# A change to a kernel

A Trainium2 kernel in Tile for eight cores. Each change is traced through the code before it is run; then its result is given, and at the end why.

## The inputs

From the reference program:

~~~python
kernel_name = 'mk_flamingo_gated_d1_seqx_r4_343800'
~~~

The reference program's inputs, by name, type and shape, before any split over the cores:

~~~text
x: bfloat16 [4, 1024, 256]
ctx_1024: bfloat16 [4, 77, 256]
g_xattn: bfloat16 [1]
g_ffn: bfloat16 [1]
L0_xattn_Wq: bfloat16 [256, 256]
L0_xattn_Wk: bfloat16 [256, 256]
L0_xattn_Wv: bfloat16 [256, 256]
L0_xattn_Wo: bfloat16 [256, 256]
L0_xattn_bq: bfloat16 [256]
L0_xattn_bk: bfloat16 [256]
L0_xattn_bv: bfloat16 [256]
L0_xattn_bo: bfloat16 [256]
L0_ffn_Wg: bfloat16 [256, 8]
L0_ffn_W1: bfloat16 [8, 256, 512]
L0_ffn_W2: bfloat16 [8, 512, 256]
~~~

## The kernel

This version passes the check below.

~~~python
from concourse import bass, mybir
import concourse.tile as tile
from concourse.libnrt import PhysicalAddress, get_dma_mask_from_physical, logical_to_physical_core_id
F32 = mybir.dt.float32
BF = mybir.dt.bfloat16
ACT = mybir.ActivationFunctionType
ALU = mybir.AluOpType
AX = mybir.AxisListType
D = 256
NH = 16
C = 77
E = 8
H = 512
NT = 4
TA = 116
def input_shard_spec():
    return {
        "x": (("core_a", "core_b"), "hbm", None),
        "ctx_1024": (("core_a", "core_b"), None, None),
    }
def kernel(tc, ins, outs):
    nc = tc.nc
    V, S, G, T, SP = nc.vector, nc.scalar, nc.gpsimd, nc.tensor, nc.sync
    out = outs[0]
    with (
        tc.sbuf_pool(name="const", bufs=1) as cp,
        tc.sbuf_pool(name="attn", bufs=NT) as ap,
        tc.sbuf_pool(name="moe", bufs=4) as mp_,
        tc.tile_pool(name="dram", bufs=NT, space=bass.MemoryType.DRAM) as dp,
        tc.psum_pool(name="psA", bufs=2) as psA,
        tc.psum_pool(name="psB", bufs=2) as psB,
        tc.psum_pool(name="psH", bufs=3) as psH,
        tc.psum_pool(name="psY", bufs=1) as psY,
    ):
        xv = ins["x"][0].rearrange("(p i) d -> p i d", i=NT)
        xin = cp.tile([128, NT, D], BF, name="xin")
        ctx = cp.tile([128, D], BF, name="ctx")
        wq = cp.tile([128, 2, 288], BF, name="wq")
        wk = cp.tile([128, 2, 288], BF, name="wk")
        wv = cp.tile([128, 2, D], BF, name="wv")
        wo = cp.tile([128, 2, D], BF, name="wo")
        wg = cp.tile([128, 2, E], BF, name="wg")
        rows = cp.tile([1, 3, 288], BF, name="rows")
        gin = cp.tile([128, 2], BF, name="gin")
        bob = cp.tile([128, D], BF, name="bob")
        def kpd(nm):
            return ins[nm].rearrange("(k p) d -> p k d", p=128)
        def row(nm):
            return ins[nm].rearrange("(o d) -> o d", o=1)
        SP.dma_start(out=xin[:, 0], in_=xv[:, 0])
        S.dma_start(out=ctx[:C, :], in_=ins["ctx_1024"][0])
        SP.dma_start(out=wk[:, :, 0:D], in_=kpd("L0_xattn_Wk"))
        S.dma_start(out=rows[:, 1, 0:D], in_=row("L0_xattn_bk"))
        SP.dma_start(out=wq[:, :, 0:D], in_=kpd("L0_xattn_Wq"))
        S.dma_start(out=rows[:, 0, 0:D], in_=row("L0_xattn_bq"))
        S.preload_act_table_set("natural_log_exp_and_others")
        SP.dma_start(out=xin[:, 1:NT], in_=xv[:, 1:NT])
        SP.dma_start(out=rows[:, 2, 0:D], in_=row("L0_xattn_bv"))
        SP.dma_start(out=wo[:], in_=kpd("L0_xattn_Wo"))
        SP.dma_start(out=wg[:], in_=kpd("L0_ffn_Wg"))
        w1 = []
        w2 = []
        for e in range(E):
            a = cp.tile([128, 2, H], BF, name=f"w1_{e}")
            SP.dma_start(out=a[:], in_=ins["L0_ffn_W1"][e].rearrange("(k p) h -> p k h", p=128))
            b = cp.tile([128, 4, D], BF, name=f"w2_{e}")
            SP.dma_start(out=b[:], in_=ins["L0_ffn_W2"][e].rearrange("(k p) d -> p k d", p=128))
            w1.append(a)
            w2.append(b)
        ident = cp.tile([128, 128], BF, name="ident")
        V.memset(ident[:], 1.0)
        G.affine_select(ident[:], ident[:], pattern=[[-1, 128]], compare_op=ALU.is_equal, fill=0.0, base=0, channel_multiplier=1)
        maskk = cp.tile([128, 6], F32, name="maskk")
        V.memset(maskk[:], 0.25)
        G.affine_select(maskk[:], maskk[:], pattern=[[-16, 6]], compare_op=ALU.is_ge, fill=0.0, base=0, channel_multiplier=1)
        G.affine_select(maskk[:], maskk[:], pattern=[[16, 6]], compare_op=ALU.is_ge, fill=0.0, base=15, channel_multiplier=-1)
        kbd = cp.tile([128, 3, 464], BF, name="kbd")
        V.memset(kbd[96:128], -1.0)
        V.memset(kbd[:, :, 462:464], 0.0)
        G.dma_start(out=wv[:], in_=kpd("L0_xattn_Wv"))
        for g in range(3):
            G.affine_select(
                kbd[96:102, g, 0:462].rearrange("p (h c) -> p h c", c=C), kbd[96:102, g, 0:462].rearrange("p (h c) -> p h c", c=C),
                pattern=[[-1, 6], [0, C]], compare_op=ALU.is_equal, fill=0.0, base=0, channel_multiplier=1,
            )
        ma = cp.tile([128, 2], F32, name="ma")
        mb = cp.tile([128, 2], F32, name="mb")
        for t, lo, hi in ((ma, C, TA), (mb, 2 * C - TA, 3 * C - TA)):
            V.memset(t[:], 1.0)
            G.affine_select(t[:, 0:1], t[:, 0:1], pattern=[[0, 1]], compare_op=ALU.is_ge, fill=0.0, base=lo - 1, channel_multiplier=-1)
            G.affine_select(t[:, 1:2], t[:, 1:2], pattern=[[0, 1]], compare_op=ALU.is_ge, fill=0.0, base=-lo, channel_multiplier=1)
            G.affine_select(t[:, 1:2], t[:, 1:2], pattern=[[0, 1]], compare_op=ALU.is_ge, fill=0.0, base=hi - 1, channel_multiplier=-1)
        G.dma_start(out=bob[:], in_=row("L0_xattn_bo").broadcast_to([128, D]))
        G.dma_start(out=gin[:, 0:1], in_=row("g_xattn").broadcast_to([128, 1]))
        G.dma_start(out=gin[:, 1:2], in_=row("g_ffn").broadcast_to([128, 1]))
        V.memset(wk[:, :, D:288], 0.0)
        V.memset(wq[:, :, D:288], 0.0)
        V.memset(rows[:, :, D:288], 0.0)
        ones1 = cp.tile([1, 128], BF, name="ones1")
        V.memset(ones1[:], 1.0)
        epst = cp.tile([128, 1], F32, name="epst")
        V.memset(epst[:], 1e-5)
        mpad = cp.tile([128, NT, 3, 102], BF, name="mpad")
        V.memset(mpad[:], 0.0)
        iot8 = cp.tile([128, E], F32, name="iot8")
        G.iota(iot8[:], pattern=[[1, E]], base=0, channel_multiplier=0, allow_small_or_imprecise_dtypes=True)
        qt = cp.tile([128, 3, 512], BF, name="qt")
        is0 = SP.partition_id() == 0
        cps = psB.tile([128, 2, 128], BF, name="cps", tag="b")
        for k in range(2):
            T.transpose(cps[:, k, 0:C], ctx[:C, k * 128:(k + 1) * 128], ident[:C, :C])
        ctxt = cp.tile([128, 2, 3, C], BF, name="ctxt")
        V.tensor_copy(ctxt[:, 0], cps[:, 0, 0:C].unsqueeze(1).broadcast_to([128, 3, C]))
        V.tensor_copy(ctxt[:, 1], cps[:, 1, 0:C].unsqueeze(1).broadcast_to([128, 3, C]))
        kps = psA.tile([128, 3, C], F32, name="kps", tag="a")
        bqc = psB.tile([128, 3], F32, name="bqc", tag="b")
        for g in range(3):
            for k in range(2):
                T.matmul(kps[0:96, g, :], lhsT=wk[:, k, 96 * g:96 * g + 96], rhs=ctxt[:, k, 0, :], start=k == 0, stop=False)
            T.matmul(kps[0:96, g, :], lhsT=rows[:, 1, 96 * g:96 * g + 96], rhs=ones1[:, 0:C], start=False, stop=True)
            T.matmul(bqc[0:96, g:g + 1], lhsT=rows[:, 0, 96 * g:96 * g + 96], rhs=ones1[:, 0:1], start=True, stop=True)
        bq = cp.tile([128, 3], F32, name="bq")
        S.copy(bq[0:96], bqc[0:96])
        for g in range(3):
            V.tensor_tensor(
                kbd[0:96, g, 0:462].rearrange("p (h c) -> p h c", c=C),
                kps[0:96, g].unsqueeze(1).broadcast_to([96, 6, C]),
                maskk[0:96].unsqueeze(2).broadcast_to([96, 6, C]),
                op=ALU.mult,
            )
        va = cp.tile([128, 5, 2, 17], BF, name="va")
        vbb = cp.tile([128, 5, 2, 17], BF, name="vbb")
        vc = cp.tile([128, 17], BF, name="vc")
        def values():
            for t, off, n, m, h0 in ((va, 0, TA, ma, 0), (vbb, TA, 3 * C - TA, mb, 1)):
                G.memset(t[:], 0.0)
                ps = psA.tile([128, D], F32, name="vps", tag="a")
                for k in range(2):
                    T.matmul(ps[0:n], lhsT=ctxt[:, k].rearrange("p r c -> p (r c)")[:, off:off + n], rhs=wv[:, k], start=k == 0, stop=False)
                T.matmul(ps[0:n], lhsT=ones1[:, 0:n], rhs=rows[:, 2, 0:D], start=False, stop=True)
                for hl in range(2):
                    src = ps[0:n, 0:240].rearrange("p (j h x) -> p j h x", h=3, x=16)[:, :, h0 + hl, :]
                    S.activation(t[0:n, :, hl, 0:16], src, ACT.Copy, scale=m[0:n, hl:hl + 1])
                G.tensor_copy(t[:, :, :, 16], m[:].unsqueeze(1).broadcast_to([128, 5, 2]))
                if h0 == 0:
                    G.memset(vc[:], 0.0)
                    S.activation(vc[0:n, 0:16], ps[0:n, 240:256], ACT.Copy, scale=m[0:n, 0:1])
                    G.tensor_copy(vc[:, 16:17], m[:, 0:1])
        tg = cp.tile([128, 2], F32, name="tg")
        tga, tgf = tg[:, 0:1], tg[:, 1:2]
        xb = cp.tile([128, NT, D], F32, name="xb")
        def gates():
            G.tensor_scalar(tg[:], gin[:], 2.0, 80.0, op0=ALU.mult, op1=ALU.min)
            S.activation(tg[:], tg[:], ACT.Exp)
            V.tensor_scalar(tg[:], tg[:], 1.0, None, op0=ALU.add)
            V.reciprocal(tg[:], tg[:])
            V.tensor_scalar(tg[:], tg[:], -2.0, 1.0, op0=ALU.mult, op1=ALU.add)
            bog = cp.tile([128, D], F32, name="bog")
            G.tensor_scalar(bog[:], bob[:], tga, 0.0, op0=ALU.mult, op1=ALU.add)
            for i in range(NT):
                G.tensor_tensor(xb[:, i], xin[:, i], bog[:], op=ALU.add)
        ob = cp.tile([128, NT, D], BF, name="ob")
        every = cp.tile([128, NT, 8, D], BF, name="every")
        outv = out[:, :, :].flatten().rearrange("(r p i d) -> p i r d", r=8, p=128, i=NT)
        def norm(dst, src, which):
            st = ap.tile([128, 6], F32, name="st" + which)
            V.bn_stats(st[:], src)
            mv = ap.tile([128, 2], F32, name="mv" + which)
            V.bn_aggr(mv[:], st[:])
            rs = ap.tile([128, 1], F32, name="rs" + which)
            S.activation(rs[:], mv[:, 1:2], ACT.Ln, bias=epst[:])
            S.activation(rs[:], rs[:], ACT.Exp, scale=-0.5)
            V.tensor_scalar(dst, src, mv[:, 0:1], rs[:], op0=ALU.subtract, op1=ALU.mult)
        x2s, xts, cws, bcs = {}, {}, {}, {}
        def attn(i):
            tsl = slice(i * 128, (i + 1) * 128)
            xn = ap.tile([128, D], BF, name="xn")
            norm(xn[:], xin[:, i], "a")
            yield
            tp = psB.tile([128, 2, 128], BF, name="tp", tag="b")
            for k in range(2):
                T.transpose(tp[:, k], xn[:, k * 128:(k + 1) * 128], ident[:])
            xt = ap.tile([128, 2, 128], BF, name="xt")
            S.copy(xt[:], tp[:])
            qp = psB.tile([128, 3, 128], F32, name="qp", tag="b")
            for g in range(3):
                for k in range(2):
                    T.matmul(qp[0:96, g], lhsT=wq[:, k, 96 * g:96 * g + 96], rhs=xt[:, k], start=k == 0, stop=k == 1)
            V.tensor_tensor(qt[0:96, :, tsl], qp[0:96], bq[0:96].unsqueeze(2).broadcast_to([96, 3, 128]), op=ALU.add)
            yield
            for g in range(3):
                sp = psA.tile([128, 512], F32, name="sp", tag="a")
                nh = 6 if g < 2 else 4
                T.matmul(sp[:, 0:nh * C], lhsT=qt[0:96, g, tsl], rhs=kbd[0:96, g, 0:nh * C], start=True, stop=True)
                V.tensor_reduce(mpad[:, i, g, 96:96 + nh], sp[:, 0:nh * C].rearrange("p (h c) -> p h c", c=C), axis=AX.X, op=ALU.max)
            yield
            mp = psB.tile([128, 3, 128], BF, name="mp", tag="b")
            for g in range(3):
                T.transpose(mp[0:102, g], mpad[:, i, g, :], ident[:])
            V.tensor_copy(qt[96:102, :, tsl], mp[96:102])
            ex = ap.tile([128, 11, 128], BF, name="ex")
            for b in range(3):
                n = 4 if b < 2 else 3
                sp = psA.tile([128, 4, 128], F32, name="spt", tag="a")
                for j in range(n):
                    t = 4 * b + j
                    g = t // 4
                    off = (t % 4 // 2) * 3 * C + (t % 2) * TA
                    T.matmul(sp[0:TA, j], lhsT=kbd[0:102, g, off:off + TA], rhs=qt[0:102, g, tsl], start=True, stop=True)
                S.activation(ex[0:TA, 4 * b:4 * b + n], sp[0:TA, 0:n], ACT.Exp)
            yield
            av = psB.tile([128, NH, 17], F32, name="av", tag="b")
            avf = av[:].rearrange("p h x -> p (h x)")
            for j in range(5):
                T.matmul(avf[:, 51 * j:51 * j + 34], lhsT=ex[0:TA, 2 * j], rhs=va[0:TA, j].rearrange("p h x -> p (h x)"), start=j == 0, stop=False, skip_group_check=True)
                T.matmul(avf[:, 51 * j + 17:51 * j + 51], lhsT=ex[0:TA, 2 * j + 1], rhs=vbb[0:TA, j].rearrange("p h x -> p (h x)"), start=False, stop=False, skip_group_check=True)
            T.matmul(avf[:, 255:272], lhsT=ex[0:TA, 10], rhs=vc[0:TA], start=False, stop=True, skip_group_check=True)
            rd = ap.tile([128, NH], F32, name="rd")
            V.reciprocal(rd[:], av[:, :, 16])
            o = ap.tile([128, NH, 16], BF, name="o")
            V.tensor_tensor(o[:], av[:, :, 0:16], rd[:].unsqueeze(2).broadcast_to([128, NH, 16]), op=ALU.mult)
            yield
            tp = psB.tile([128, 2, 128], BF, name="tp", tag="b")
            of = o[:].rearrange("p h x -> p (h x)")
            for k in range(2):
                T.transpose(tp[:, k], of[:, k * 128:(k + 1) * 128], ident[:])
            ot = ap.tile([128, 2, 128], BF, name="ot")
            S.copy(ot[:], tp[:])
            wps = psB.tile([128, D], F32, name="wps", tag="b")
            for k in range(2):
                T.matmul(wps[:], lhsT=ot[:, k], rhs=wo[:, k], start=k == 0, stop=k == 1)
            x2 = ap.tile([128, D], F32, name="x2")
            V.scalar_tensor_tensor(x2[:], wps[:], tga, xb[:, i], op0=ALU.mult, op1=ALU.add)
            yield
            xn2 = ap.tile([128, D], BF, name="xn2")
            norm(xn2[:], x2[:], "b")
            yield
            tp = psB.tile([128, 2, 128], BF, name="tp", tag="b")
            for k in range(2):
                T.transpose(tp[:, k], xn2[:, k * 128:(k + 1) * 128], ident[:])
            xt2 = ap.tile([128, 2, 128], BF, name="xt2")
            S.copy(xt2[:], tp[:])
            x2s[i], xts[i] = x2, xt2
            lp = psB.tile([128, E], F32, name="lp", tag="b")
            for k in range(2):
                T.matmul(lp[:], lhsT=xt2[:, k], rhs=wg[:, k], start=k == 0, stop=k == 1)
            lg = ap.tile([128, E], F32, name="lg")
            V.tensor_copy(lg[:], lp[:])
            yield
            m8 = ap.tile([128, 8], F32, name="m8")
            V.max(out=m8[:], in_=lg[:])
            ix = ap.tile([128, 8], mybir.dt.uint32, name="ix")
            V.max_index(out=ix[:], in_max=m8[:], in_values=lg[:])
            ixf = ap.tile([128, 2], F32, name="ixf")
            V.tensor_copy(ixf[:], ix[:, 0:2])
            nm = ap.tile([128, 1], F32, name="nm")
            V.tensor_scalar(nm[:], m8[:, 0:1], -1.0, None, op0=ALU.mult)
            ee = ap.tile([128, 8], F32, name="ee")
            ss = ap.tile([128, 1], F32, name="ss")
            S.activation(ee[:], m8[:], ACT.Exp, bias=nm[:], accum_out=ss[:])
            dn = ap.tile([128, 1], F32, name="dn")
            V.tensor_scalar(dn[:], ss[:], 1e-8, ee[:, 0:1], op0=ALU.mult, op1=ALU.add)
            V.tensor_tensor(dn[:], dn[:], ee[:, 1:2], op=ALU.add)
            w12 = ap.tile([128, 2], F32, name="w12")
            if i == 0:
                V.reciprocal(dn[:], dn[:])
                V.tensor_scalar(w12[:], ee[:, 0:2], dn[:], tgf, op0=ALU.mult, op1=ALU.mult)
            else:
                ld = ap.tile([128, 1], F32, name="ld")
                S.activation(ld[:], dn[:], ACT.Ln)
                V.tensor_scalar(ld[:], ld[:], m8[:, 0:1], -0.5, op0=ALU.add, op1=ALU.mult)
                S.activation(w12[:], m8[:, 0:2], ACT.Exp, bias=ld[:], scale=0.5)
            cw = ap.tile([128, E], F32 if i == 0 else BF, name="cw0" if i == 0 else "cw")
            c2 = ap.tile([128, E], F32, name="c2")
            c1 = ap.tile([128, E], F32, name="c1")
            V.tensor_scalar(c2[:], iot8[:], ixf[:, 1:2], w12[:, 1:2], op0=ALU.is_equal, op1=ALU.mult)
            V.tensor_scalar(c1[:], iot8[:], ixf[:, 0:1], w12[:, 0:1], op0=ALU.is_equal, op1=ALU.mult)
            V.tensor_tensor(cw[:], c1[:], c2[:], op=ALU.add)
            cws[i] = cw
            if i:
                ds = dp.tile([E, 128], BF, name="ds")
                SP.dma_start(out=ds[:].rearrange("e p -> p e"), in_=cw[:], allow_slow_non_contiguous=True)
                bc = ap.tile([128, E, 128], BF, name="bc")
                SP.dma_start(out=bc[:].rearrange("p e t -> p (e t)"), in_=ds[:].rearrange("e t -> (e t)").unsqueeze(0).broadcast_to([128, E * 128]))
                bcs[i] = bc
        units = {}
        def front(u):
            i, e = divmod(u, E)
            if i == 0:
                src = xts[i][:]
            else:
                if e % 2 == 0:
                    xs = mp_.tile([128, 2, 2, 128], BF, name="xs")
                    G.tensor_tensor(
                        xs[:], xts[i][:].unsqueeze(1).broadcast_to([128, 2, 2, 128]),
                        bcs[i][:, e:e + 2].unsqueeze(2).broadcast_to([128, 2, 2, 128]), op=ALU.mult,
                    )
                    units["xs"] = xs
                src = units["xs"][:, e % 2]
            hp = psH.tile([128, 4, 128], F32, name="hp")
            for h in range(4):
                for k in range(2):
                    T.matmul(hp[:, h], lhsT=w1[e][:, k, h * 128:(h + 1) * 128], rhs=src[:, k], start=k == 0, stop=k == 1)
            r = mp_.tile([128, 4, 128], BF, name="r")
            S.activation(r[:], hp[:], ACT.Relu)
            r2 = mp_.tile([128, 4, 128], BF, name="r2")
            V.tensor_tensor(r2[:], r[:], r[:], op=ALU.mult)
            units[u] = r2
        def back(u):
            i, e = divmod(u, E)
            r2 = units.pop(u)
            if i == 0 or e == 0:
                units["yp"] = psY.tile([128, D], F32, name="yp")
            yp = units["yp"]
            for h in range(4):
                T.matmul(yp[:], lhsT=r2[:, h], rhs=w2[e][:, h], start=h == 0 and (i == 0 or e == 0), stop=h == 3 and (i == 0 or e == E - 1))
            x2 = x2s[i]
            if i == 0:
                dst = ob[:, i] if e == E - 1 else x2[:]
                V.scalar_tensor_tensor(dst, yp[:], cws[i][:, e:e + 1], x2[:], op0=ALU.mult, op1=ALU.add)
            elif e == E - 1:
                V.scalar_tensor_tensor(ob[:, i], yp[:], tgf, x2[:], op0=ALU.mult, op1=ALU.add)
            if e == E - 1:
                send(i)
        with tc.collective(replica_groups=[list(range(8))], shared_outs=[every[:]], sems=NT) as cc:
            def send(i):
                for arm in tc.SwitchCoreId([mybir.EngineType.Pool], n=256):
                    me = int(arm) % 128
                    rank = arm.logical % 8
                    first = arm.logical - rank
                    def phys(r):
                        return logical_to_physical_core_id(first + r, arm.node_id_4, trn_type="TRN2")
                    if rank:
                        dst = PhysicalAddress.from_phys(phys(0), node_id=arm.node_id_4)
                        cc.remote_dma(
                            every[:, i, rank],
                            ob[:, i],
                            remote_sem=cc.sems[i],
                            pid=dst.pnc,
                            routing_id=dst.rid,
                            dma_engine_mask=get_dma_mask_from_physical(me, phys(0)),
                        )
                    else:
                        if i == 0:
                            cc.wait_entry_barrier(synchronizes=[every[:, i, 1:8]])
                        n = sum(get_dma_mask_from_physical(phys(r), me).bit_count() for r in range(1, 8))
                        cc.wait_inc(cc.sems[i], n, acquire=[every[:, i, 1:8]])
            def store(i):
                SP.dma_start(out=outv[:, i, 1:8], in_=every[:, i, 1:8], cond=is0, bounds_check="skip_entire_dma")
                S.dma_start(out=outv[:, i, 0], in_=ob[:, i])
            gens = [attn(i) for i in range(NT)]
            def step(i, n=1):
                for _ in range(n):
                    next(gens[i], None)
            step(0, 2)
            values()
            step(0, 1)
            gates()
            step(1, 2)
            step(0, 1)
            step(1, 1)
            step(0, 1)
            step(2, 1)
            step(0, 1)
            step(1, 1)
            step(0, 1)
            step(2, 1)
            step(0, 1)
            step(1, 1)
            LAG = 2
            sched = {0: [(0, 1), (2, 1)], 1: [(1, 1)], 2: [(3, 1), (1, 1)], 3: [(2, 1), (1, 1)], 4: [(1, 1), (3, 1)], 5: [(2, 1)], 6: [(2, 1)], 7: [(3, 1)],
                     8: [(2, 1)], 9: [(2, 1)], 10: [(2, 1), (3, 1)], 11: [(2, 1)], 12: [(3, 1)], 13: [(3, 1)], 14: [(3, 1)], 15: [(3, 1)], 16: [(3, 1)], 17: [(3, 1)], 18: [(3, 1)]}
            for u in range(NT * E + LAG):
                if u < NT * E:
                    if u % E == 0:
                        while u // E not in xts or (u and u // E not in bcs):
                            step(u // E)
                    front(u)
                if u >= LAG:
                    back(u - LAG)
                for i, n in sched.get(u, ()):
                    step(i, n)
            for i in range(NT):
                store(i)
~~~

## The check

Each version is built for the chip and then run in the instruction-level simulator with its race detector on. The run must end, and the outputs must be finite and agree with the reference within bounds. A version can fail by a data race, a semaphore race, a deadlock, NaN or inf, wrong values, a read of memory that it has not written, or a refusal by the build. The simulator fills memory that was never written with NaN and refuses most reads of bytes that still belong to an earlier tile. Tile gives a tile its slot at its first write; tiles of one tag take their slots in the order in which the code first writes them, while other ready work may be reordered; a deadlock over slots is found when the kernel is built.

## Change 1, to the kernel above

~~~diff
--- before.py
+++ after.py
@@ -26,6 +26,7 @@
         tc.sbuf_pool(name="const", bufs=1) as cp,
         tc.sbuf_pool(name="attn", bufs=NT) as ap,
         tc.sbuf_pool(name="moe", bufs=4) as mp_,
+        tc.sbuf_pool(name="scaled", bufs=8) as xp,
         tc.tile_pool(name="dram", bufs=NT, space=bass.MemoryType.DRAM) as dp,
         tc.psum_pool(name="psA", bufs=2) as psA,
         tc.psum_pool(name="psB", bufs=2) as psB,
@@ -40,22 +41,30 @@
         wv = cp.tile([128, 2, D], BF, name="wv")
         wo = cp.tile([128, 2, D], BF, name="wo")
         wg = cp.tile([128, 2, E], BF, name="wg")
-        rows = cp.tile([1, 3, 288], BF, name="rows")
+        rows = cp.tile([128, 4, 288], BF, name="rows")
+        ones = cp.tile([128, 128], BF, name="ones")
         gin = cp.tile([128, 2], BF, name="gin")
-        bob = cp.tile([128, D], BF, name="bob")
         def kpd(nm):
             return ins[nm].rearrange("(k p) d -> p k d", p=128)
         def row(nm):
             return ins[nm].rearrange("(o d) -> o d", o=1)
+        S.preload_act_table_set("natural_log_exp_and_others")
+        V.memset(ones[:], 1.0)
+        V.memset(rows[:], 0.0)
+        V.memset(wk[:, :, D:288], 0.0)
+        V.memset(wq[:, :, D:288], 0.0)
         SP.dma_start(out=xin[:, 0], in_=xv[:, 0])
         S.dma_start(out=ctx[:C, :], in_=ins["ctx_1024"][0])
         SP.dma_start(out=wk[:, :, 0:D], in_=kpd("L0_xattn_Wk"))
-        S.dma_start(out=rows[:, 1, 0:D], in_=row("L0_xattn_bk"))
+        S.dma_start(out=rows[0:1, 1, 0:D], in_=row("L0_xattn_bk"))
         SP.dma_start(out=wq[:, :, 0:D], in_=kpd("L0_xattn_Wq"))
-        S.dma_start(out=rows[:, 0, 0:D], in_=row("L0_xattn_bq"))
-        S.preload_act_table_set("natural_log_exp_and_others")
+        S.dma_start(out=rows[0:1, 0, 0:D], in_=row("L0_xattn_bq"))
         SP.dma_start(out=xin[:, 1:NT], in_=xv[:, 1:NT])
-        SP.dma_start(out=rows[:, 2, 0:D], in_=row("L0_xattn_bv"))
+        SP.dma_start(out=wv[:], in_=kpd("L0_xattn_Wv"))
+        SP.dma_start(out=rows[0:1, 2, 0:D], in_=row("L0_xattn_bv"))
+        SP.dma_start(out=rows[0:1, 3, 0:D], in_=row("L0_xattn_bo"))
+        SP.dma_start(out=gin[:, 0:1], in_=row("g_xattn").broadcast_to([128, 1]))
+        SP.dma_start(out=gin[:, 1:2], in_=row("g_ffn").broadcast_to([128, 1]))
         SP.dma_start(out=wo[:], in_=kpd("L0_xattn_Wo"))
         SP.dma_start(out=wg[:], in_=kpd("L0_ffn_Wg"))
         w1 = []
@@ -68,138 +77,152 @@
             w1.append(a)
             w2.append(b)
         ident = cp.tile([128, 128], BF, name="ident")
-        V.memset(ident[:], 1.0)
-        G.affine_select(ident[:], ident[:], pattern=[[-1, 128]], compare_op=ALU.is_equal, fill=0.0, base=0, channel_multiplier=1)
-        maskk = cp.tile([128, 6], F32, name="maskk")
-        V.memset(maskk[:], 0.25)
-        G.affine_select(maskk[:], maskk[:], pattern=[[-16, 6]], compare_op=ALU.is_ge, fill=0.0, base=0, channel_multiplier=1)
-        G.affine_select(maskk[:], maskk[:], pattern=[[16, 6]], compare_op=ALU.is_ge, fill=0.0, base=15, channel_multiplier=-1)
+        G.affine_select(ident[:], ones[:], pattern=[[-1, 128]], compare_op=ALU.is_equal, fill=0.0, base=0, channel_multiplier=1)
+        maskk = cp.tile([128, 6, C], BF, name="maskk")
+        quart = cp.tile([128, 1], BF, name="quart")
+        neg = cp.tile([128, 1], BF, name="neg")
+        V.memset(quart[:], 0.25)
+        V.memset(neg[:], -1.0)
+        G.affine_select(maskk[0:96], quart[0:96].unsqueeze(2).broadcast_to([96, 6, C]), pattern=[[-16, 6], [0, C]], compare_op=ALU.is_ge, fill=0.0, base=0, channel_multiplier=1)
+        G.affine_select(maskk[0:96], maskk[0:96], pattern=[[16, 6], [0, C]], compare_op=ALU.is_ge, fill=0.0, base=15, channel_multiplier=-1)
         kbd = cp.tile([128, 3, 464], BF, name="kbd")
-        V.memset(kbd[96:128], -1.0)
-        V.memset(kbd[:, :, 462:464], 0.0)
-        G.dma_start(out=wv[:], in_=kpd("L0_xattn_Wv"))
-        for g in range(3):
-            G.affine_select(
-                kbd[96:102, g, 0:462].rearrange("p (h c) -> p h c", c=C), kbd[96:102, g, 0:462].rearrange("p (h c) -> p h c", c=C),
-                pattern=[[-1, 6], [0, C]], compare_op=ALU.is_equal, fill=0.0, base=0, channel_multiplier=1,
-            )
+        mpad = cp.tile([128, NT, 3, 102], BF, name="mpad")
+        V.memset(mpad[:], 0.0)
+        epst = cp.tile([128, 1], F32, name="epst")
+        V.memset(epst[:], 1e-5)
+        iot8 = cp.tile([128, E], F32, name="iot8")
+        qt = cp.tile([128, 3, 512], BF, name="qt")
+        is0 = SP.partition_id() == 0
         ma = cp.tile([128, 2], F32, name="ma")
         mb = cp.tile([128, 2], F32, name="mb")
-        for t, lo, hi in ((ma, C, TA), (mb, 2 * C - TA, 3 * C - TA)):
-            V.memset(t[:], 1.0)
-            G.affine_select(t[:, 0:1], t[:, 0:1], pattern=[[0, 1]], compare_op=ALU.is_ge, fill=0.0, base=lo - 1, channel_multiplier=-1)
-            G.affine_select(t[:, 1:2], t[:, 1:2], pattern=[[0, 1]], compare_op=ALU.is_ge, fill=0.0, base=-lo, channel_multiplier=1)
-            G.affine_select(t[:, 1:2], t[:, 1:2], pattern=[[0, 1]], compare_op=ALU.is_ge, fill=0.0, base=hi - 1, channel_multiplier=-1)
-        G.dma_start(out=bob[:], in_=row("L0_xattn_bo").broadcast_to([128, D]))
-        G.dma_start(out=gin[:, 0:1], in_=row("g_xattn").broadcast_to([128, 1]))
-        G.dma_start(out=gin[:, 1:2], in_=row("g_ffn").broadcast_to([128, 1]))
-        V.memset(wk[:, :, D:288], 0.0)
-        V.memset(wq[:, :, D:288], 0.0)
-        V.memset(rows[:, :, D:288], 0.0)
-        ones1 = cp.tile([1, 128], BF, name="ones1")
-        V.memset(ones1[:], 1.0)
-        epst = cp.tile([128, 1], F32, name="epst")
-        V.memset(epst[:], 1e-5)
-        mpad = cp.tile([128, NT, 3, 102], BF, name="mpad")
-        V.memset(mpad[:], 0.0)
-        iot8 = cp.tile([128, E], F32, name="iot8")
-        G.iota(iot8[:], pattern=[[1, E]], base=0, channel_multiplier=0, allow_small_or_imprecise_dtypes=True)
-        qt = cp.tile([128, 3, 512], BF, name="qt")
-        is0 = SP.partition_id() == 0
-        cps = psB.tile([128, 2, 128], BF, name="cps", tag="b")
-        for k in range(2):
-            T.transpose(cps[:, k, 0:C], ctx[:C, k * 128:(k + 1) * 128], ident[:C, :C])
-        ctxt = cp.tile([128, 2, 3, C], BF, name="ctxt")
-        V.tensor_copy(ctxt[:, 0], cps[:, 0, 0:C].unsqueeze(1).broadcast_to([128, 3, C]))
-        V.tensor_copy(ctxt[:, 1], cps[:, 1, 0:C].unsqueeze(1).broadcast_to([128, 3, C]))
-        kps = psA.tile([128, 3, C], F32, name="kps", tag="a")
-        bqc = psB.tile([128, 3], F32, name="bqc", tag="b")
-        for g in range(3):
-            for k in range(2):
-                T.matmul(kps[0:96, g, :], lhsT=wk[:, k, 96 * g:96 * g + 96], rhs=ctxt[:, k, 0, :], start=k == 0, stop=False)
-            T.matmul(kps[0:96, g, :], lhsT=rows[:, 1, 96 * g:96 * g + 96], rhs=ones1[:, 0:C], start=False, stop=True)
-            T.matmul(bqc[0:96, g:g + 1], lhsT=rows[:, 0, 96 * g:96 * g + 96], rhs=ones1[:, 0:1], start=True, stop=True)
-        bq = cp.tile([128, 3], F32, name="bq")
-        S.copy(bq[0:96], bqc[0:96])
-        for g in range(3):
-            V.tensor_tensor(
-                kbd[0:96, g, 0:462].rearrange("p (h c) -> p h c", c=C),
-                kps[0:96, g].unsqueeze(1).broadcast_to([96, 6, C]),
-                maskk[0:96].unsqueeze(2).broadcast_to([96, 6, C]),
-                op=ALU.mult,
-            )
+        V.memset(ma[:], 1.0)
+        V.memset(mb[:], 1.0)
         va = cp.tile([128, 5, 2, 17], BF, name="va")
         vbb = cp.tile([128, 5, 2, 17], BF, name="vbb")
         vc = cp.tile([128, 17], BF, name="vc")
-        def values():
-            for t, off, n, m, h0 in ((va, 0, TA, ma, 0), (vbb, TA, 3 * C - TA, mb, 1)):
+        V.memset(vc[:], 0.0)
+        ctxt = cp.tile([128, 2, 3, C], BF, name="ctxt")
+        kb = cp.tile([128, 3, C], BF, name="kb")
+        def ctx_t():
+            cps = psB.tile([128, 2, 128], BF, name="cps", tag="b")
+            for k in range(2):
+                T.transpose(cps[:, k, 0:C], ctx[:C, k * 128:(k + 1) * 128], ident[:C, :C])
+            V.tensor_copy(ctxt[:, :, 0], cps[:, :, 0:C])
+            return cps
+        def ctx_rest():
+            S.copy(ctxt[:, :, 1:3], ctxt[:, :, 0:1].broadcast_to([128, 2, 2, C]))
+        def keys_mm():
+            kps = psH.tile([128, 3, C], F32, name="kps", tag="hp")
+            for g in range(3):
+                for k in range(2):
+                    T.matmul(kps[0:96, g, :], lhsT=wk[:, k, 96 * g:96 * g + 96], rhs=ctxt[:, k, 0, :], start=k == 0, stop=False)
+                T.matmul(kps[0:96, g, :], lhsT=rows[:, 1, 96 * g:96 * g + 96], rhs=ones[:, 0:C], start=False, stop=True)
+            S.copy(kb[0:96], kps[0:96])
+        def keys_bd(g, eng):
+            n = 6 if g < 2 else 4
+            eng.tensor_tensor(
+                kbd[0:96, g, 0:n * C].rearrange("p (h c) -> p h c", c=C),
+                kb[0:96, g].unsqueeze(1).broadcast_to([96, n, C]),
+                maskk[0:96, 0:n], op=ALU.mult,
+            )
+        def keys_ind(g):
+            n = 6 if g < 2 else 4
+            G.affine_select(
+                kbd[96:102, g, 0:n * C].rearrange("p (h c) -> p h c", c=C), neg[96:102].unsqueeze(2).broadcast_to([6, n, C]),
+                pattern=[[-1, n], [0, C]], compare_op=ALU.is_equal, fill=0.0, base=0, channel_multiplier=1,
+            )
+        def pool_consts():
+            for t, lo, hi in ((ma, C, TA), (mb, 2 * C - TA, 3 * C - TA)):
+                G.affine_select(t[:, 0:1], t[:, 0:1], pattern=[[0, 1]], compare_op=ALU.is_ge, fill=0.0, base=lo - 1, channel_multiplier=-1)
+                G.affine_select(t[:, 1:2], t[:, 1:2], pattern=[[0, 1]], compare_op=ALU.is_ge, fill=0.0, base=-lo, channel_multiplier=1)
+                G.affine_select(t[:, 1:2], t[:, 1:2], pattern=[[0, 1]], compare_op=ALU.is_ge, fill=0.0, base=hi - 1, channel_multiplier=-1)
+            for t, m in ((va, ma), (vbb, mb)):
                 G.memset(t[:], 0.0)
-                ps = psA.tile([128, D], F32, name="vps", tag="a")
-                for k in range(2):
-                    T.matmul(ps[0:n], lhsT=ctxt[:, k].rearrange("p r c -> p (r c)")[:, off:off + n], rhs=wv[:, k], start=k == 0, stop=False)
-                T.matmul(ps[0:n], lhsT=ones1[:, 0:n], rhs=rows[:, 2, 0:D], start=False, stop=True)
-                for hl in range(2):
-                    src = ps[0:n, 0:240].rearrange("p (j h x) -> p j h x", h=3, x=16)[:, :, h0 + hl, :]
-                    S.activation(t[0:n, :, hl, 0:16], src, ACT.Copy, scale=m[0:n, hl:hl + 1])
                 G.tensor_copy(t[:, :, :, 16], m[:].unsqueeze(1).broadcast_to([128, 5, 2]))
-                if h0 == 0:
-                    G.memset(vc[:], 0.0)
-                    S.activation(vc[0:n, 0:16], ps[0:n, 240:256], ACT.Copy, scale=m[0:n, 0:1])
-                    G.tensor_copy(vc[:, 16:17], m[:, 0:1])
+            G.tensor_copy(vc[:, 16:17], ma[:, 0:1])
+            G.iota(iot8[:], pattern=[[1, E]], base=0, channel_multiplier=0, allow_small_or_imprecise_dtypes=True)
+        def values(t, off, n, m, h0):
+            ps = psH.tile([128, D], F32, name="vps", tag="hp")
+            for k in range(2):
+                T.matmul(ps[0:n], lhsT=ctxt[:, k].rearrange("p r c -> p (r c)")[:, off:off + n], rhs=wv[:, k], start=k == 0, stop=False)
+            T.matmul(ps[0:n], lhsT=ones[:, 0:n], rhs=rows[:, 2, 0:D], start=False, stop=True)
+            for hl in range(2):
+                src = ps[0:n, 0:240].rearrange("p (j h x) -> p j h x", h=3, x=16)[:, :, h0 + hl, :]
+                S.activation(t[0:n, :, hl, 0:16], src, ACT.Copy, scale=m[0:n, hl:hl + 1])
+            if h0 == 0:
+                S.activation(vc[0:n, 0:16], ps[0:n, 240:256], ACT.Copy, scale=m[0:n, 0:1])
         tg = cp.tile([128, 2], F32, name="tg")
         tga, tgf = tg[:, 0:1], tg[:, 1:2]
-        xb = cp.tile([128, NT, D], F32, name="xb")
         def gates():
             G.tensor_scalar(tg[:], gin[:], 2.0, 80.0, op0=ALU.mult, op1=ALU.min)
             S.activation(tg[:], tg[:], ACT.Exp)
-            V.tensor_scalar(tg[:], tg[:], 1.0, None, op0=ALU.add)
+            G.tensor_scalar(tg[:], tg[:], 1.0, None, op0=ALU.add)
             V.reciprocal(tg[:], tg[:])
             V.tensor_scalar(tg[:], tg[:], -2.0, 1.0, op0=ALU.mult, op1=ALU.add)
-            bog = cp.tile([128, D], F32, name="bog")
-            G.tensor_scalar(bog[:], bob[:], tga, 0.0, op0=ALU.mult, op1=ALU.add)
-            for i in range(NT):
-                G.tensor_tensor(xb[:, i], xin[:, i], bog[:], op=ALU.add)
         ob = cp.tile([128, NT, D], BF, name="ob")
         every = cp.tile([128, NT, 8, D], BF, name="every")
         outv = out[:, :, :].flatten().rearrange("(r p i d) -> p i r d", r=8, p=128, i=NT)
-        def norm(dst, src, which):
+        x2s, xts, cws, bcs = {}, {}, {}, {}
+        def norm(dst, src, which, eng):
             st = ap.tile([128, 6], F32, name="st" + which)
             V.bn_stats(st[:], src)
             mv = ap.tile([128, 2], F32, name="mv" + which)
             V.bn_aggr(mv[:], st[:])
+            yield
             rs = ap.tile([128, 1], F32, name="rs" + which)
             S.activation(rs[:], mv[:, 1:2], ACT.Ln, bias=epst[:])
             S.activation(rs[:], rs[:], ACT.Exp, scale=-0.5)
-            V.tensor_scalar(dst, src, mv[:, 0:1], rs[:], op0=ALU.subtract, op1=ALU.mult)
-        x2s, xts, cws, bcs = {}, {}, {}, {}
+            yield
+            eng.tensor_scalar(dst, src, mv[:, 0:1], rs[:], op0=ALU.subtract, op1=ALU.mult)
+        def transposed(src, name):
+            tp = psB.tile([128, 2, 128], BF, name="tp", tag="b")
+            for k in range(2):
+                T.transpose(tp[:, k], src[:, k * 128:(k + 1) * 128], ident[:])
+            yield
+            t = ap.tile([128, 2, 128], BF, name=name)
+            S.copy(t[:], tp[:])
+            return t
         def attn(i):
             tsl = slice(i * 128, (i + 1) * 128)
             xn = ap.tile([128, D], BF, name="xn")
-            norm(xn[:], xin[:, i], "a")
-            yield
-            tp = psB.tile([128, 2, 128], BF, name="tp", tag="b")
-            for k in range(2):
-                T.transpose(tp[:, k], xn[:, k * 128:(k + 1) * 128], ident[:])
-            xt = ap.tile([128, 2, 128], BF, name="xt")
-            S.copy(xt[:], tp[:])
+            yield from norm(xn[:], xin[:, i], "a", V if i == 0 else G)
+            yield
+            xt = yield from transposed(xn, "xt")
+            yield
             qp = psB.tile([128, 3, 128], F32, name="qp", tag="b")
             for g in range(3):
                 for k in range(2):
-                    T.matmul(qp[0:96, g], lhsT=wq[:, k, 96 * g:96 * g + 96], rhs=xt[:, k], start=k == 0, stop=k == 1)
-            V.tensor_tensor(qt[0:96, :, tsl], qp[0:96], bq[0:96].unsqueeze(2).broadcast_to([96, 3, 128]), op=ALU.add)
-            yield
-            for g in range(3):
+                    T.matmul(qp[0:96, g], lhsT=wq[:, k, 96 * g:96 * g + 96], rhs=xt[:, k], start=k == 0, stop=False)
+                T.matmul(qp[0:96, g], lhsT=rows[:, 0, 96 * g:96 * g + 96], rhs=ones[:], start=False, stop=True)
+            yield
+            S.copy(qt[0:96, :, tsl], qp[0:96])
+            yield
+            def scores(g):
                 sp = psA.tile([128, 512], F32, name="sp", tag="a")
                 nh = 6 if g < 2 else 4
                 T.matmul(sp[:, 0:nh * C], lhsT=qt[0:96, g, tsl], rhs=kbd[0:96, g, 0:nh * C], start=True, stop=True)
+                return sp
+            def rowmax(g, sp):
+                nh = 6 if g < 2 else 4
                 V.tensor_reduce(mpad[:, i, g, 96:96 + nh], sp[:, 0:nh * C].rearrange("p (h c) -> p h c", c=C), axis=AX.X, op=ALU.max)
+            s0 = scores(0)
+            s1 = scores(1)
+            yield
+            rowmax(0, s0)
+            s2 = scores(2)
+            yield
+            rowmax(1, s1)
+            yield
+            rowmax(2, s2)
             yield
             mp = psB.tile([128, 3, 128], BF, name="mp", tag="b")
             for g in range(3):
                 T.transpose(mp[0:102, g], mpad[:, i, g, :], ident[:])
+            yield
             V.tensor_copy(qt[96:102, :, tsl], mp[96:102])
+            yield
             ex = ap.tile([128, 11, 128], BF, name="ex")
-            for b in range(3):
+            def shifted(b):
                 n = 4 if b < 2 else 3
                 sp = psA.tile([128, 4, 128], F32, name="spt", tag="a")
                 for j in range(n):
@@ -207,7 +230,19 @@
                     g = t // 4
                     off = (t % 4 // 2) * 3 * C + (t % 2) * TA
                     T.matmul(sp[0:TA, j], lhsT=kbd[0:102, g, off:off + TA], rhs=qt[0:102, g, tsl], start=True, stop=True)
+                return sp
+            def expo(b, sp):
+                n = 4 if b < 2 else 3
                 S.activation(ex[0:TA, 4 * b:4 * b + n], sp[0:TA, 0:n], ACT.Exp)
+            t0 = shifted(0)
+            yield
+            expo(0, t0)
+            t1 = shifted(1)
+            yield
+            expo(1, t1)
+            t2 = shifted(2)
+            yield
+            expo(2, t2)
             yield
             av = psB.tile([128, NH, 17], F32, name="av", tag="b")
             avf = av[:].rearrange("p h x -> p (h x)")
@@ -215,89 +250,94 @@
                 T.matmul(avf[:, 51 * j:51 * j + 34], lhsT=ex[0:TA, 2 * j], rhs=va[0:TA, j].rearrange("p h x -> p (h x)"), start=j == 0, stop=False, skip_group_check=True)
                 T.matmul(avf[:, 51 * j + 17:51 * j + 51], lhsT=ex[0:TA, 2 * j + 1], rhs=vbb[0:TA, j].rearrange("p h x -> p (h x)"), start=False, stop=False, skip_group_check=True)
             T.matmul(avf[:, 255:272], lhsT=ex[0:TA, 10], rhs=vc[0:TA], start=False, stop=True, skip_group_check=True)
+            yield
             rd = ap.tile([128, NH], F32, name="rd")
             V.reciprocal(rd[:], av[:, :, 16])
             o = ap.tile([128, NH, 16], BF, name="o")
             V.tensor_tensor(o[:], av[:, :, 0:16], rd[:].unsqueeze(2).broadcast_to([128, NH, 16]), op=ALU.mult)
             yield
-            tp = psB.tile([128, 2, 128], BF, name="tp", tag="b")
-            of = o[:].rearrange("p h x -> p (h x)")
-            for k in range(2):
-                T.transpose(tp[:, k], of[:, k * 128:(k + 1) * 128], ident[:])
-            ot = ap.tile([128, 2, 128], BF, name="ot")
-            S.copy(ot[:], tp[:])
+            ot = yield from transposed(o[:].rearrange("p h x -> p (h x)"), "ot")
+            yield
             wps = psB.tile([128, D], F32, name="wps", tag="b")
             for k in range(2):
-                T.matmul(wps[:], lhsT=ot[:, k], rhs=wo[:, k], start=k == 0, stop=k == 1)
+                T.matmul(wps[:], lhsT=ot[:, k], rhs=wo[:, k], start=k == 0, stop=False)
+            T.matmul(wps[:], lhsT=ones[:], rhs=rows[:, 3, 0:D], start=False, stop=True)
+            yield
             x2 = ap.tile([128, D], F32, name="x2")
-            V.scalar_tensor_tensor(x2[:], wps[:], tga, xb[:, i], op0=ALU.mult, op1=ALU.add)
-            yield
+            V.scalar_tensor_tensor(x2[:], wps[:], tga, xin[:, i], op0=ALU.mult, op1=ALU.add)
             xn2 = ap.tile([128, D], BF, name="xn2")
-            norm(xn2[:], x2[:], "b")
-            yield
-            tp = psB.tile([128, 2, 128], BF, name="tp", tag="b")
-            for k in range(2):
-                T.transpose(tp[:, k], xn2[:, k * 128:(k + 1) * 128], ident[:])
-            xt2 = ap.tile([128, 2, 128], BF, name="xt2")
-            S.copy(xt2[:], tp[:])
+            yield from norm(xn2[:], x2[:], "b", V)
+            yield
+            xt2 = yield from transposed(xn2, "xt2")
             x2s[i], xts[i] = x2, xt2
+            yield
             lp = psB.tile([128, E], F32, name="lp", tag="b")
             for k in range(2):
                 T.matmul(lp[:], lhsT=xt2[:, k], rhs=wg[:, k], start=k == 0, stop=k == 1)
+            yield
             lg = ap.tile([128, E], F32, name="lg")
             V.tensor_copy(lg[:], lp[:])
-            yield
             m8 = ap.tile([128, 8], F32, name="m8")
             V.max(out=m8[:], in_=lg[:])
+            nm = ap.tile([128, 1], F32, name="nm")
+            V.tensor_scalar(nm[:], m8[:, 0:1], -1.0, None, op0=ALU.mult)
             ix = ap.tile([128, 8], mybir.dt.uint32, name="ix")
             V.max_index(out=ix[:], in_max=m8[:], in_values=lg[:])
             ixf = ap.tile([128, 2], F32, name="ixf")
             V.tensor_copy(ixf[:], ix[:, 0:2])
-            nm = ap.tile([128, 1], F32, name="nm")
-            V.tensor_scalar(nm[:], m8[:, 0:1], -1.0, None, op0=ALU.mult)
+            yield
             ee = ap.tile([128, 8], F32, name="ee")
             ss = ap.tile([128, 1], F32, name="ss")
             S.activation(ee[:], m8[:], ACT.Exp, bias=nm[:], accum_out=ss[:])
+            yield
             dn = ap.tile([128, 1], F32, name="dn")
             V.tensor_scalar(dn[:], ss[:], 1e-8, ee[:, 0:1], op0=ALU.mult, op1=ALU.add)
             V.tensor_tensor(dn[:], dn[:], ee[:, 1:2], op=ALU.add)
-            w12 = ap.tile([128, 2], F32, name="w12")
-            if i == 0:
-                V.reciprocal(dn[:], dn[:])
-                V.tensor_scalar(w12[:], ee[:, 0:2], dn[:], tgf, op0=ALU.mult, op1=ALU.mult)
-            else:
+            def spread(w12, name, dt):
+                c2 = ap.tile([128, E], F32, name="c2")
+                c1 = ap.tile([128, E], F32, name="c1")
+                cw = ap.tile([128, E], dt, name=name)
+                V.tensor_scalar(c2[:], iot8[:], ixf[:, 1:2], w12[:, 1:2], op0=ALU.is_equal, op1=ALU.mult)
+                V.tensor_scalar(c1[:], iot8[:], ixf[:, 0:1], w12[:, 0:1], op0=ALU.is_equal, op1=ALU.mult)
+                V.tensor_tensor(cw[:], c1[:], c2[:], op=ALU.add)
+                return cw
+            if NY[i]:
+                rn = ap.tile([128, 1], F32, name="rn")
+                V.reciprocal(rn[:], dn[:])
+                w12 = ap.tile([128, 2], F32, name="w12")
+                V.tensor_scalar(w12[:], ee[:, 0:2], rn[:], tgf, op0=ALU.mult, op1=ALU.mult)
+                cws[i] = spread(w12, "cw", F32)
+            if NY[i] < E:
                 ld = ap.tile([128, 1], F32, name="ld")
                 S.activation(ld[:], dn[:], ACT.Ln)
+                yield
                 V.tensor_scalar(ld[:], ld[:], m8[:, 0:1], -0.5, op0=ALU.add, op1=ALU.mult)
-                S.activation(w12[:], m8[:, 0:2], ACT.Exp, bias=ld[:], scale=0.5)
-            cw = ap.tile([128, E], F32 if i == 0 else BF, name="cw0" if i == 0 else "cw")
-            c2 = ap.tile([128, E], F32, name="c2")
-            c1 = ap.tile([128, E], F32, name="c1")
-            V.tensor_scalar(c2[:], iot8[:], ixf[:, 1:2], w12[:, 1:2], op0=ALU.is_equal, op1=ALU.mult)
-            V.tensor_scalar(c1[:], iot8[:], ixf[:, 0:1], w12[:, 0:1], op0=ALU.is_equal, op1=ALU.mult)
-            V.tensor_tensor(cw[:], c1[:], c2[:], op=ALU.add)
-            cws[i] = cw
-            if i:
+                yield
+                s12 = ap.tile([128, 2], F32, name="s12")
+                S.activation(s12[:], m8[:, 0:2], ACT.Exp, bias=ld[:], scale=0.5)
+                yield
+                sw = spread(s12, "sw", BF)
                 ds = dp.tile([E, 128], BF, name="ds")
-                SP.dma_start(out=ds[:].rearrange("e p -> p e"), in_=cw[:], allow_slow_non_contiguous=True)
+                SP.dma_start(out=ds[:].rearrange("e p -> p e"), in_=sw[:], allow_slow_non_contiguous=True)
                 bc = ap.tile([128, E, 128], BF, name="bc")
-                SP.dma_start(out=bc[:].rearrange("p e t -> p (e t)"), in_=ds[:].rearrange("e t -> (e t)").unsqueeze(0).broadcast_to([128, E * 128]))
+                n = E - NY[i]
+                SP.dma_start(out=bc[:, NY[i]:].rearrange("p e t -> p (e t)"), in_=ds[NY[i]:].rearrange("e t -> (e t)").unsqueeze(0).broadcast_to([128, n * 128]))
                 bcs[i] = bc
+        NY = [8, 4, 0, 0]
+        xss = {}
         units = {}
+        def scale(i, e, eng):
+            xs = xp.tile([128, 2, 2, 128], BF, name="xs")
+            eng.tensor_tensor(
+                xs[:], xts[i][:].unsqueeze(1).broadcast_to([128, 2, 2, 128]),
+                bcs[i][:, e:e + 2].unsqueeze(2).broadcast_to([128, 2, 2, 128]), op=ALU.mult,
+            )
+            xss[i, e] = xs[:, 0]
+            xss[i, e + 1] = xs[:, 1]
         def front(u):
             i, e = divmod(u, E)
-            if i == 0:
-                src = xts[i][:]
-            else:
-                if e % 2 == 0:
-                    xs = mp_.tile([128, 2, 2, 128], BF, name="xs")
-                    G.tensor_tensor(
-                        xs[:], xts[i][:].unsqueeze(1).broadcast_to([128, 2, 2, 128]),
-                        bcs[i][:, e:e + 2].unsqueeze(2).broadcast_to([128, 2, 2, 128]), op=ALU.mult,
-                    )
-                    units["xs"] = xs
-                src = units["xs"][:, e % 2]
-            hp = psH.tile([128, 4, 128], F32, name="hp")
+            src = xts[i][:] if e < NY[i] else xss[i, e]
+            hp = psH.tile([128, 4, 128], F32, name="hp", tag="hp")
             for h in range(4):
                 for k in range(2):
                     T.matmul(hp[:, h], lhsT=w1[e][:, k, h * 128:(h + 1) * 128], rhs=src[:, k], start=k == 0, stop=k == 1)
@@ -309,19 +349,18 @@
         def back(u):
             i, e = divmod(u, E)
             r2 = units.pop(u)
-            if i == 0 or e == 0:
+            first = e <= NY[i]
+            last = e < NY[i] or e == E - 1
+            if first:
                 units["yp"] = psY.tile([128, D], F32, name="yp")
             yp = units["yp"]
             for h in range(4):
-                T.matmul(yp[:], lhsT=r2[:, h], rhs=w2[e][:, h], start=h == 0 and (i == 0 or e == 0), stop=h == 3 and (i == 0 or e == E - 1))
-            x2 = x2s[i]
-            if i == 0:
+                T.matmul(yp[:], lhsT=r2[:, h], rhs=w2[e][:, h], start=h == 0 and first, stop=h == 3 and last)
+            if last:
+                x2 = x2s[i]
                 dst = ob[:, i] if e == E - 1 else x2[:]
-                V.scalar_tensor_tensor(dst, yp[:], cws[i][:, e:e + 1], x2[:], op0=ALU.mult, op1=ALU.add)
-            elif e == E - 1:
-                V.scalar_tensor_tensor(ob[:, i], yp[:], tgf, x2[:], op0=ALU.mult, op1=ALU.add)
-            if e == E - 1:
-                send(i)
+                w = cws[i][:, e:e + 1] if e < NY[i] else tgf
+                V.scalar_tensor_tensor(dst, yp[:], w, x2[:], op0=ALU.mult, op1=ALU.add)
         with tc.collective(replica_groups=[list(range(8))], shared_outs=[every[:]], sems=NT) as cc:
             def send(i):
                 for arm in tc.SwitchCoreId([mybir.EngineType.Pool], n=256):
@@ -346,39 +385,63 @@
                         n = sum(get_dma_mask_from_physical(phys(r), me).bit_count() for r in range(1, 8))
                         cc.wait_inc(cc.sems[i], n, acquire=[every[:, i, 1:8]])
             def store(i):
+                SP.dma_start(out=outv[:, i, 0], in_=ob[:, i])
                 SP.dma_start(out=outv[:, i, 1:8], in_=every[:, i, 1:8], cond=is0, bounds_check="skip_entire_dma")
-                S.dma_start(out=outv[:, i, 0], in_=ob[:, i])
             gens = [attn(i) for i in range(NT)]
-            def step(i, n=1):
-                for _ in range(n):
+            def step(*tiles):
+                for i in tiles:
                     next(gens[i], None)
-            step(0, 2)
-            values()
-            step(0, 1)
-            gates()
-            step(1, 2)
-            step(0, 1)
-            step(1, 1)
-            step(0, 1)
-            step(2, 1)
-            step(0, 1)
-            step(1, 1)
-            step(0, 1)
-            step(2, 1)
-            step(0, 1)
-            step(1, 1)
-            LAG = 2
-            sched = {0: [(0, 1), (2, 1)], 1: [(1, 1)], 2: [(3, 1), (1, 1)], 3: [(2, 1), (1, 1)], 4: [(1, 1), (3, 1)], 5: [(2, 1)], 6: [(2, 1)], 7: [(3, 1)],
-                     8: [(2, 1)], 9: [(2, 1)], 10: [(2, 1), (3, 1)], 11: [(2, 1)], 12: [(3, 1)], 13: [(3, 1)], 14: [(3, 1)], 15: [(3, 1)], 16: [(3, 1)], 17: [(3, 1)], 18: [(3, 1)]}
-            for u in range(NT * E + LAG):
-                if u < NT * E:
-                    if u % E == 0:
-                        while u // E not in xts or (u and u // E not in bcs):
-                            step(u // E)
-                    front(u)
-                if u >= LAG:
-                    back(u - LAG)
-                for i, n in sched.get(u, ()):
-                    step(i, n)
+            def until(d, i):
+                while i not in d:
+                    step(i)
+            def scales(i):
+                until(bcs, i)
+                for e in range(NY[i], E, 2):
+                    scale(i, e, V if e == NY[i] else G)
+            with tc.manual_schedule(engines={getattr(mybir.EngineType, n) for n in ("PE", "DVE", "Activation", "Pool")}):
+                ctx_t()
+                step(0)
+                keys_mm()
+                step(0, 0)
+                keys_bd(0, V)
+                keys_ind(0)
+                keys_bd(1, V)
+                step(0, 0)
+                ctx_rest()
+                keys_bd(2, G)
+                keys_ind(1)
+                keys_ind(2)
+                step(0, 0, 1)
+                pool_consts()
+                step(0, 1, 0, 1, 0, 1)
+                values(va, 0, TA, ma, 0)
+                step(0, 1, 0, 1)
+                gates()
+                values(vbb, TA, 3 * C - TA, mb, 1)
+                step(0, 0, 1, 0, 1, 0, 1, 0, 1, 2)
+                n = 0
+                while 0 not in xts:
+                    step(0, 1)
+                    n += 1
+                    if n % 2:
+                        step(2)
+                plan = [(0, 1)] * 6 + [(1, 2)] * 4 + [(2, 1)] * 4 + [(2,), (2, 3)] * 8 + [(3,)] * 30
+                acts = {4: [("scale", 1)], 10: [("send", 0)], 13: [("scale", 2)], 18: [("send", 1)], 21: [("scale", 3)], 26: [("send", 2)], 33: [("send", 3)]}
+                LAG = 2
+                N = NT * E
+                for u in range(N + LAG):
+                    if u < N:
+                        until(xts, u // E)
+                        if (u // E, u % E) not in xss and u % E >= NY[u // E]:
+                            scales(u // E)
+                        front(u)
+                    step(*(plan.pop(0) if plan else ()))
+                    if u >= LAG:
+                        if NY[(u - LAG) // E]:
+                            until(cws, (u - LAG) // E)
+                        back(u - LAG)
+                    for what, *a in acts.get(u, ()):
+                        {"scale": scales, "send": send}[what](*a)
+                    step(*(plan.pop(0) if plan else ()))
             for i in range(NT):
                 store(i)
~~~

### Trace

**Step 1. Hunks in order.**
- Pool `xp` ("scaled", 8 buffers) is added for tag `xs`.
- `rows` grows to [128, 4, 288], `ones` is [128, 128], `bob` goes. The memsets of `rows`, `wk` and `wq` move ahead of the loads; `wv`, `bo` and the gates load on SP.
- `ident` is selected from `ones`; `maskk` becomes [128, 6, C] in BF, built from `quart`. `neg` replaces the -1 fill of `kbd`. Both memsets of `kbd` are removed.
- Setup becomes functions: `ctx_t`, `ctx_rest`, `keys_mm`, `keys_bd`, `keys_ind`, `pool_consts`, `values`. `kps` and `vps` move to psH, tag `hp`.
- `bq` and `xb` go; their biases enter as matmuls with `rows` and `ones`.
- `attn` is cut into finer segments; tile 1 splits its experts by `NY = [8, 4, 0, 0]`.
- `scale`, `front` and `back` follow `NY`; `send` moves into a table.
- A manual schedule fixes the order on PE, DVE, Activation and Pool; `step`, `plan` and `acts` give it.

**Step 2. Bias matmuls.** Are the 127 extra contraction rows defined? `V.memset(rows[:], 0.0)` covers all 128 partitions and four rows, then each DMA overwrites partition 0, columns 0:256. `ones` is 1 everywhere. The product is the bias row plus zeros. `wk` and `wq` columns 256:288 are zeroed. This closes on those memsets. For `x2`, `wps` now holds o·Wo + bo, and `wps*tga + xin` equals the old sum with `bog`.

**Step 3. Masks and small constants.** `maskk[0:96]` is written in full by the first select, with [96, 6, 77] from a one-column broadcast; partitions above 95 are never read, since `keys_bd` takes `maskk[0:96, 0:n]`. `vc` is zeroed, then its column 16 and rows 0:116 are filled. `va` and `vbb` are zeroed on Pool in `pool_consts`, before `values` writes 0:16 on ScalarE. `quart` and `neg` are memset whole. The GpSimd operands here are all SBUF, so the Trainium skill's page "PSUM — Partial Sum Buffer", which bars GpSimd from PSUM, is respected: `keys_bd(2, G)` reads `kb`, the SBUF copy, not `kps`.

**Step 4. Who writes `kbd` now?** The removed lines were `V.memset(kbd[96:128], -1.0)` and `V.memset(kbd[:, :, 462:464], 0.0)`. The remaining writers are two:
- `keys_bd`: `kbd[0:96, g, 0:n * C]`
- `keys_ind`: `kbd[96:102, g, 0:n * C]`

with `n = 6 if g < 2 else 4`. So g = 0 and g = 1 have columns 0:462 written on partitions 0:102, and g = 2 has columns 0:308. The tile is 464 wide.

The readers:
- `scores(g)` reads `kbd[0:96, g, 0:nh * C]`, with 462, 462 and 308 columns. Each is exactly written.
- `shifted(b)` reads `kbd[0:102, g, off:off + TA]` with `off = (t % 4 // 2) * 3 * C + (t % 2) * TA`, TA = 116, 3C = 231.

By hand for b = 0:
- t=0: off 0, columns 0:116.
- t=1: off 116, columns 116:232.
- t=2: off 231, columns 231:347.
- t=3: off 231 + 116 = 347, columns 347:463.

Column 462 is in the last range and no line writes it.
For b = 1, g = 1, t = 7 repeats this: column 462 again. For b = 2, g = 2: t=8 reads 0:116, t=9 reads 116:232, t=10 reads 231:347. Columns 308 to 346 are unwritten there, 39 columns on 102 partitions.

**Step 5. Could another line have initialised those bytes?** After `kbd = cp.tile([128, 3, 464], BF, name="kbd")` the next lines concern `mpad` and its memset, which is another tile. `kbd` appears otherwise only in `keys_bd`, `keys_ind`, `scores` and `shifted`. In the pool `cp` only this one tile is created under that name, so no earlier tile under that name supplies data. The bytes are never written.

**Step 6. Could the value be harmless?** Column 462 is the stationary operand's column 115, so it feeds output partition 115 of `sp[0:TA, 3]`. `S.activation(ex[0:TA, ...], sp[0:TA, 0:n], ACT.Exp)` reads that partition. `avf` then contracts `ex[0:TA, 3]` against `vbb[0:TA]`, whose row 115 is zero since `values` fills n = 115 rows of columns 0:16 and `mb`, copied to column 16, is zero at row 115. NaN times zero is NaN, so the zero row would not hide it. The read itself occurs at the first `shifted(0)` of tile 0, fourth matmul, on every core.

**Step 7. Does anything fail earlier: slots under the manual order?** Segments of `attn`: psB tiles are first written in segments 4, 6, 12, 18, 20, 22, 26 and 28 and last read in the next segment, so each generator holds at most one. The prologue calls bring tile 0 to segment 17, tile 1 to 10, tile 2 to 1. Ten trips of `while 0 not in xts` give 27, 20 and 6. Tiles 1 and 2 then hold both psB slots. At u = 0, tile 0's segment 28 needs a third; it is released by tile 1's segment 21, a ScalarE copy of `tp`. Ahead of it on ScalarE is the Relu of unit 0, whose matmuls precede segment 28 on PE, so no cycle arises. Tile 2's `qp` is read at u = 3 in its segment 7. Before that, tiles 0 and 1 use one remaining slot alternately: `lp` read in 29, then `wps` in 22, read in 23, then `tp` in 26, read in 27.

For psA, tile 0 holds `t1` when tile 1 writes its two scores. The second needs `expo(1, t1)`, a ScalarE operation that does not depend on it. `t2` then needs `rowmax(0)` of tile 1, on DVE. Both proceed.

PSUM is 2 + 2 + 3 + 1 = 8 banks, unchanged.

**Step 8. Remaining places.** `xs`: two tiles for token tile 1, four each for 2 and 3; of ten, the ninth and tenth reuse slots whose fronts (units 12 to 15) were traced before u = 21. `bc[:, 4:]` for tile 1 is written and read from e = 4 only. `back`: for i = 1, units 0..3 are single, e = 4 starts (`first = e <= NY[i]`) and e = 7 stops. `send(0)` at u = 10 follows `back(7)` at u = 9; `send(3)` at u = 33 follows `back(31)` in that trip. No fault appears in these.

**Step 9. Weighing.** One fault is certain on every schedule: `shifted` reads columns of `kbd` that the removed memsets used to cover, 462 for g < 2 and 308:347 for g = 2. The first such access is t = 3 of tile 0. The NaN fill would also carry into `ex` and `av`, but the read of unwritten memory comes first. Nothing found before it stops the build. The forecast is a failure by a read of never-written memory, with NaN as its nearest other form.

Verdict before the run: it reads memory that it has not written, or goes out of bounds (chance of passing: 4 in 100).

### Result

The version read memory that it had not written, or went out of bounds.

~~~text
concourse.bass_interp.WorkerFailure: Worker process crashed during simulation: 1 (exit code 1), 2 (exit code 1), 3 (exit code 1), 4 (exit code 1), 5 (exit code 1), 6 (exit code 1), 7 (exit code 1), 8 (exit code 1)
Worker 1 raised RuntimeError: Attempt to read data for sbuf tensor kbd_190 (id: 36) accessed memory that's partially uninitialized
(The other workers' errors are in this exception's `raised`, and on stderr.)
~~~

## Trying a fix

Steps 4 to 6 found this: the partially uninitialized `kbd_190` is `kbd`, whose column 462 for g below 2 and columns 308:347 for g = 2 `shifted` reads unwritten. A repair that leaves the readers as they are must supply finite bytes there on partitions 0:102; zeros at the tile's creation do.

~~~diff
--- before.py
+++ after.py
@@ -87,4 +87,6 @@
         G.affine_select(maskk[0:96], maskk[0:96], pattern=[[16, 6], [0, C]], compare_op=ALU.is_ge, fill=0.0, base=15, channel_multiplier=-1)
         kbd = cp.tile([128, 3, 464], BF, name="kbd")
+        V.memset(kbd[:, 0:2, 462:464], 0.0)
+        V.memset(kbd[:, 2, 4 * C:464], 0.0)
         mpad = cp.tile([128, NT, 3, 102], BF, name="mpad")
         V.memset(mpad[:], 0.0)
~~~

With the two memsets, `shifted` finds every column of its ranges written. The zero columns give scores of 0, so `Exp` gives 1, and the zero rows of `vbb` and `vc` remove it. The memsets touch no column that `keys_bd` or `keys_ind` writes, add no tile and stand before the manual schedule. What remains is a fault hidden by the crash: the sends inside the manual schedule, or the rounding of `kb` to BF. Chance of passing: 86 in 100.

The patched version passed the check.

The pass confirms that the two memsets suffice in the build and the simulator, and that neither risk named in the forecast, the sends inside the manual schedule and the rounding of `kb`, fails the check; the patched version was not run on a chip. The patch cures the fault: it gives the padding columns defined zeros and adds no order between engines beyond their readers. It puts back a fill of the padding columns only, and keeps the rest of the change.

## Why change 1 failed

The rule that decides the case is stated in the check: a version fails by a read of memory that it has not written. `shifted` makes such a read of `kbd`, and that the result then meets zero rows of `vbb` and `vc` does not excuse it. Before the change, the two memsets of `kbd` and the six-head product into `kbd[0:96, g, 0:462]` for every g protected these columns.

On a chip (not run) those zero rows cancel finite leftovers, while leftovers whose exponential is infinite or NaN would give NaN.

The trace in hindsight. The forecast was right, and by the real cause: step 4's hand run, 347:463 against 462 written columns, decided it, with step 5 excluding another writer.

Step 9 is false in "that the removed memsets used to cover, 462 for g < 2 and 308:347 for g = 2". For g = 2 the memsets covered columns 308:347 only on partitions 96:128. Partitions 0:96 were written by the old `V.tensor_tensor`.

The patched version only adds two memsets, so its pass bears out, for the build and the simulator, step 7's finding of no deadlock over slots and step 8's of no fault.

To carry over. When a change drops a fill or narrows a producer to the useful columns, compute the columns and partitions that every consumer reads, padding included, and compare them with what the remaining lines write.
